# A change to a kernel

A Trainium2 kernel in raw Bass. Each change is traced through the code before it is run; then its result is given, and at the end why.

## The inputs

From the reference program:

~~~python
kernel_name = 'mk_gnn_resnorm_d4_gnn_r32_8c142a'
~~~

The reference program's inputs, by name, type and shape:

~~~text
x: float32 [3125, 256]
src: int32 [53125]
dst: int32 [53125]
edge_attr_3: float32 [53125, 3]
edge_type_16: int32 [53125]
L0_gnn_Wf: float32 [16, 256, 256]
L0_gnn_Wb: float32 [16, 256, 256]
L0_gnn_loop_weight: float32 [256, 256]
L0_gnn_forward_bias: float32 [256]
L0_gnn_backward_bias: float32 [256]
L0_gnn_self_bias: float32 [256]
L1_gnn_W: float32 [256, 256]
L1_gnn_a_src: float32 [8, 32]
L1_gnn_a_dst: float32 [8, 32]
L1_gnn_edge_W: float32 [256, 3]
L1_gnn_edge_b: float32 [256]
L1_gnn_bias: float32 [256]
L2_gnn_W1: float32 [256, 256]
L2_gnn_att_src1: float32 [1, 4, 64]
L2_gnn_att_dst1: float32 [1, 4, 64]
L2_gnn_b1: float32 [256]
L2_gnn_W2: float32 [256, 256]
L2_gnn_att_src2: float32 [1, 4, 64]
L2_gnn_att_dst2: float32 [1, 4, 64]
L2_gnn_b2: float32 [256]
L3_gnn_W: float32 [256, 256]
L3_gnn_a_src: float32 [8, 32]
L3_gnn_a_dst: float32 [8, 32]
L3_gnn_bias: float32 [256]
~~~

## The kernel

This version passes the check below. Parts that the changes do not touch are left out, as marked.

~~~python
from contextlib import ExitStack
import concourse.bass as bass
from concourse import mybir
ALU = mybir.AluOpType
ACT = mybir.ActivationFunctionType
AX = mybir.AxisListType
F32 = mybir.dt.float32
BF16 = mybir.dt.bfloat16
I32 = mybir.dt.int32
P = 128
NODES = 3125
EDGES = 53125
FEAT = 256
RELS = 16
WINDOWS = -(-NODES // P)
NODES_PAD = WINDOWS * P
CHUNK = 44
CHUNKS = 10
TILES = CHUNK * CHUNKS
assert EDGES // P + WINDOWS <= TILES
SCAN_ROWS = 11
SCAN_TILES = CHUNK // SCAN_ROWS
# ... lines 23 to 28 left out
QT = TILES // QUARTERS
SEG_ROWS = CHUNKS * SCAN_ROWS
ROW = 264
COLS = 266
NTC = 272
STEP = 4
TURNS = CHUNK // STEP
# ... lines 36 to 38 left out
C_IDENT, C_IOTA, C_ONES, C_BEFORE, C_WINOH, C_PART, C_WIN, C_TILE, C_ROW = 0, 128, 256, 384, 509, 534, 539, 540, 544
# ... lines 40 to 43 left out
    def done(self, instruction):
        instruction.then_inc(self.sem, 1)
        self.n += 1
    def settled(self, engine):
        if self.n or not isinstance(self.base, int):
            engine.wait_ge(self.sem, self.base + self.n)
# ... lines 50 to 62 left out
def group_edges(nc, tag, cst, d, dram, g):
    with ExitStack() as ctx:
        def sb(name, shape, dt=F32):
            return ctx.enter_context(nc.sbuf_tensor(f"{tag}_{name}", shape, dt))
# ... lines 67 to 70 left out
        lane_ps = [ctx.enter_context(nc.psum_tensor(f"{tag}_lane_ps{i}", [P, 512], F32)) for i in range(2)]
# ... lines 72 to 171 left out
                sp.dma_start(dram["tile_win"][way].rearrange("(q p) -> q p", q=QUARTERS),
                             g["tile_win4"][:, way, :]).then_inc(rows_in, 16)
            sp.wait_ge(rows_in, 32)
            sp.dma_start(g["tile_win"][:, :, :], dram["tile_win"].rearrange("(a w) t -> a w t", a=1)).then_inc(rows_in, 16)
# ... lines 176 to 190 left out
        def _(pe):
# ... lines 192 to 199 left out
            def lanes(n, views):
# ... lines 201 to 203 left out
                for q, v in enumerate(views):
                    k, m = v.shape[0], v.shape[1]
                    mm = pe.transpose(lane_ps[n % 2][0:m, q * QT:q * QT + k], v, cst[0:k, C_IDENT:C_IDENT + k])
# ... lines 207 to 358 left out
def project_relations(nc, tag, cst, d, dram, g):
    with ExitStack() as ctx:
        def sb(name, shape, dt=F32):
            return ctx.enter_context(nc.sbuf_tensor(f"{tag}_{name}", shape, dt))
# ... lines 363 to 367 left out
        xt_ps = [ctx.enter_context(nc.psum_tensor(f"{tag}_xt_ps{i}", [P, 512], F32)) for i in range(2)]
        out_ps = [ctx.enter_context(nc.psum_tensor(f"{tag}_out_ps{i}", [P, 512], F32)) for i in range(4)]
# ... lines 370 to 379 left out
        PAIRS = RELS
        AHEAD = 2
        block = ctx.enter_context(nc.Block())
        @block.sync
        def _(sp):
# ... lines 385 to 392 left out
            def store(w, par):
                for st in range(4):
                    way, half = st // 2, st % 2
# ... lines 396 to 418 left out
        def _(pe):
# ... lines 420 to 422 left out
            def body(w, par):
                pe.wait_ge(x_in[par], (w + (2 - par)) * 8)
                pe.wait_ge(xt_taken, w + 1)
                for k in range(2):
                    mm = pe.transpose(xt_ps[par][:, k * P:(k + 1) * P], xw[:, par, k * P:(k + 1) * P],
                                      cst[:, C_IDENT:C_IDENT + P])
                mm.then_inc(xt_done, 1)
                pe.wait_ge(xt_taken, w + 1 + AHEAD)
                for n in range(PAIRS):
                    way, r = n // 8, 2 * (n % 8)
                    pe.wait_ge(out_taken[n % 2], w * (PAIRS // 2) + n // 2 - 1 + AHEAD)
                    for k in range(2):
                        mm = pe.matmul(out_ps[n % 4][:, :], xt[:, par, k, :],
                                       w_sb[:, way, k, r:r + 2, :].rearrange("p r f -> p (r f)"),
                                       start=(k == 0), stop=(k == 1))
                    mm.then_inc(out_done, 1)
            each_window(pe, body)
        def take(eng, copy, lane):
            def body(w, par):
                for n in range(lane, PAIRS, 2):
                    st = n // 4
                    eng.wait_ge(out_done, (w + AHEAD) * PAIRS + n + 1)
                    if n % 4 < 2:
                        eng.wait_ge(stage_free[st], w + 1)
                    copy(stage[:, st, 2 * (n % 4):2 * (n % 4) + 2, :].rearrange("p r f -> p (r f)"),
                         out_ps[n % 4][:, :]).then_inc(out_taken[lane], 1)
            return body
        @block.vector
        def _(v):
            v.sem_inc(out_taken[0], AHEAD)
            each_window(v, take(v, v.tensor_copy, 0))
        @block.scalar
        def _(act):
            act.sem_inc(out_taken[1], AHEAD)
            act.sem_inc(xt_taken, AHEAD)
            odd_banks = take(act, act.copy, 1)
            def body(w, par):
                act.wait_ge(xt_done, w + 1 + AHEAD)
                act.wait_ge(out_done, (w + AHEAD - 1) * PAIRS)
                act.copy(xt[:, par, :, :].rearrange("p k e -> p (k e)"), xt_ps[par][:, 0:2 * P]).then_inc(xt_taken, 1)
                odd_banks(w, par)
            each_window(act, body)
def grouped_slots(nc, tag, cst, dram, g):
    with ExitStack() as ctx:
        def sb(name, shape, dt=F32):
            return ctx.enter_context(nc.sbuf_tensor(f"{tag}_{name}", shape, dt))
# ... lines 469 to 471 left out
        lane_ps = [ctx.enter_context(nc.psum_tensor(f"{tag}_lane_ps{i}", [P, 512], F32)) for i in range(2)]
# ... lines 473 to 482 left out
        def _(pe):
            pe.wait_ge(fields_made, 2 * QUARTERS)
            for i in range(2):
                for q in range(QUARTERS):
                    mm = pe.transpose(lane_ps[i][:, q * QT:(q + 1) * QT], field[:, i, q, :], cst[0:QT, C_IDENT:C_IDENT + QT])
                mm.then_inc(lanes_done, 1)
# ... lines 489 to 499 left out
def scan_tables(nc, tag, cst, dram, g):
    with ExitStack() as ctx:
        def sb(name, shape, dt=F32):
            return ctx.enter_context(nc.sbuf_tensor(f"{tag}_{name}", shape, dt))
# ... lines 504 to 511 left out
        last_ps = ctx.enter_context(nc.psum_tensor(f"{tag}_last_ps", [P, 512], F32))
# ... lines 513 to 520 left out
        def _(sp):
# ... lines 522 to 528 left out
            for way in range(2):
                sp.dma_start(dram["breaks"][way], brk_h[:, way, :]).then_inc(breaks_out, 16)
            sp.wait_ge(breaks_out, 32)
            for way, to in enumerate((g["break_f"], g["break_b"])):
                for h in range(8):
                    sp.dma_start(to[h * SCAN_ROWS:(h + 1) * SCAN_ROWS, :, :],
                                 dram["breaks"][way].rearrange("(k c) e -> c k e", c=SCAN_ROWS)).then_inc(breaks_in, 16)
            sp.wait_ge(breaks_in, 16 * 16)
        @block.tensor
        def _(pe):
# ... lines 539 to 542 left out
            for b in range(SCAN_TILES):
                mm = pe.transpose(last_ps[:, b * P:b * P + SEG_ROWS], last[:, b * P:(b + 1) * P], ident)
            mm.then_inc(turned, 1)
        @block.vector
        def _(v):
# ... lines 548 to 551 left out
            s.done(v.tensor_copy(g["slot_rows"][:, :], slots[:, :]))
            s.done(v.tensor_copy(g["pick_row"][:, :], cst[0:SEG_ROWS, C_IDENT:C_IDENT + SEG_ROWS]))
# ... lines 554 to 572 left out
            for b in range(SCAN_TILES):
                s.done(v.tensor_copy(
                    g["last"][:, :].rearrange("p (k c b) -> p (k c) b", c=SCAN_ROWS, b=SCAN_TILES)[:, :, b],
                    last_ps[:, b * P:b * P + SEG_ROWS]))
            s.settled(v)
def take_rows(gp, table, rows, cur, idx, free, ahead, landed, copied, width):
    def chunk(k, turn, half):
        gp.wait_ge(free, (k - 1) * CHUNK + ahead)
        gp.sem_inc(copied, 1)
        gp.tensor_copy(cur[:, half, :], idx[:, bass.ds(k * CHUNK, CHUNK)]).then_inc(copied, 1)
        gp.wait_ge(copied, (k + 1) * 3 - 1)
        gp.sem_inc(copied, 1)
        for j in range(CHUNK):
            gp.indirect_dma_start(out=rows[:, half, j, 0:width], out_offset=None, in_=table,
                                  in_offset=bass.IndirectOffsetOnAxis(ap=cur[:, half, j:j + 1], axis=0))\
                .then_inc(landed[half], 16)
    with gp.Fori(0, CHUNKS // 2) as i:
        for half in range(2):
            chunk(i * 2 + half, i, half)
def each_chunk(engine, body):
    with engine.Fori(0, CHUNKS // 2) as i:
# ... lines 594 to 601 stand in the diff
        cur = ctx.enter_context(nc.sbuf_tensor(f"{tag}_cur", [P, 2, CHUNK], I32))
        onehot = ctx.enter_context(nc.sbuf_tensor(f"{tag}_onehot", [P, 2, 2, P], F32))
        sum_ps = [ctx.enter_context(nc.psum_tensor(f"{tag}_sum_ps{i}", [P, 512], F32)) for i in range(STEP)]
        slot, idx = (g["dst_slot"], g["fwd_idx"]) if way == 0 else (g["src_slot"], g["bwd_idx"])
        landed = g["landed"][tag]
# ... lines 607 to 609 left out
        sum_made = sem("sum_made")
        sum_taken = sem("sum_taken")
        chunks_begun = sem("chunks_begun")
        AHEAD = 2 * CHUNK
        block = ctx.enter_context(nc.Block())
        @block.gpsimd
        def _(gp):
            take_rows(gp, dram[("rel_table_f", "rel_table_b")[way]], rows, cur, idx, sum_made, AHEAD, landed, copied, FEAT)
        @block.tensor
        def _(pe):
            pe.sem_inc(sum_made, AHEAD)
            pe.wait_ge(cleared, 2)
            def chunk(k, i, half):
                pe.wait_ge(landed[half], (i + 1) * (16 * CHUNK))
                pe.sem_inc(chunks_begun, 1)
                with pe.Fori(0, TURNS) as turn:
                    for j in range(STEP):
                        if j % 2 == 0:
                            pe.wait_ge(onehot_made, k * (2 * TURNS + 2) + turn * 2 + (j // 2 + 1))
                        pe.wait_ge(sum_taken, k * CHUNK + turn * STEP + (j + 1))
                        pe.matmul(sum_ps[j][:, 0:FEAT + 1], onehot[:, j // 2, j % 2, :],
                                  rows[:, half, bass.ds(turn * STEP + j, 1), 0:FEAT + 1].rearrange("p a f -> p (a f)"),
                                  start=True, stop=True).then_inc(sum_made, 1)
            each_chunk(pe, chunk)
        @block.vector
        def _(v):
            v.sem_inc(sum_taken, STEP)
            v.memset(acc[:, :, :], 0.0).then_inc(cleared, 1)
            v.memset(rows[:, :, :, FEAT:FEAT + 1], 1.0).then_inc(cleared, 1)
            v.wait_ge(cleared, 2)
            regs = [v.alloc_register(f"{tag}_v_window{j}") for j in range(STEP)]
# ... lines 641 to 645 left out
            def chunk(k, i, half):
                v.wait_ge(sum_made, k * CHUNK + AHEAD)
                for sub in range(2):
                    make(k * CHUNK, sub)
                with v.Fori(0, TURNS) as turn:
                    windows = tile_windows(v, regs, g["tile_win"], way, k * CHUNK + turn * STEP)
                    for sub in range(2):
                        v.wait_ge(sum_made, k * CHUNK + turn * STEP + (2 * sub + 2 + AHEAD))
                        make(k * CHUNK + turn * STEP + STEP, sub)
                        for j in (2 * sub, 2 * sub + 1):
                            v.wait_ge(sum_taken, k * CHUNK + turn * STEP + (j + STEP))
                            a = acc[:, bass.ds(windows[j], 1), 0:FEAT + 1].rearrange("p a f -> p (a f)")
                            v.tensor_tensor(a, a, sum_ps[j][:, 0:FEAT + 1], ALU.add).then_inc(sum_taken, 1)
# ... lines 659 to 661 left out
def finish(nc, tag, cst, kind, heads, d, dram, g, rows, acc, acc_b, nt, x_from, x_to, bias_name, out):
    D = FEAT // heads
    with ExitStack() as ctx:
        def sb(name, shape, dt=F32):
            return ctx.enter_context(nc.sbuf_tensor(f"{tag}_{name}", shape, dt))
# ... lines 667 to 677 left out
        ps = [ctx.enter_context(nc.psum_tensor(f"{tag}_fin_ps{i}", [P, 512], F32)) for i in range(4)]
# ... lines 679 to 712 left out
        if kind == "relations":
            @block.tensor
            def _(pe):
                pe.wait_ge(x_in, loads)
                for w in range(WINDOWS):
                    if w >= 2:
                        pe.wait_ge(turned_out, w - 1)
                    for k in range(2):
                        mm = pe.transpose(ps[w % 2][:, k * P:(k + 1) * P], x[:, w, k * P:(k + 1) * P],
                                          cst[:, C_IDENT:C_IDENT + P])
                    mm.then_inc(turned, 1)
# ... lines 724 to 726 left out
                    for k in range(2):
                        mm = pe.matmul(ps[2 + w % 2][:, 0:FEAT], xt[:, w % 2, k, :], loop_w[:, k, :],
                                       start=(k == 0), stop=(k == 1))
                    mm.then_inc(looped, 1)
# ... lines 731 to 751 left out
        def _(v):
# ... lines 753 to 757 left out
            if kind == "relations":
# ... lines 759 to 774 left out
                for w in range(WINDOWS):
                    v.wait_ge(looped, w + 1)
                    v.scalar_tensor_tensor(out=acc[:, w, 0:FEAT], in0=ps[2 + w % 2][:, 0:FEAT], scalar=2.0,
                                           in1=acc[:, w, 0:FEAT], op0=ALU.mult, op1=ALU.add).then_inc(loop_taken, 1)
# ... lines 779 to 840 left out
def project_nodes(nc, tag, cst, heads, self_edge, d, dram, nt, x_from, w_name, a_src_name, a_dst_name):
    D = FEAT // heads
    with ExitStack() as ctx:
        def sb(name, shape, dt=F32):
            return ctx.enter_context(nc.sbuf_tensor(f"{tag}_{name}", shape, dt))
# ... lines 846 to 852 left out
        xt_ps = [ctx.enter_context(nc.psum_tensor(f"{tag}_xt_ps{i}", [P, 512], F32)) for i in range(2)]
        h_ps = [ctx.enter_context(nc.psum_tensor(f"{tag}_h_ps{i}", [P, 512], F32)) for i in range(2)]
# ... lines 855 to 863 left out
        AHEAD = 2
        block = ctx.enter_context(nc.Block())
        @block.sync
        def _(sp):
            sp.dma_start(w_sb[:, :, 0:FEAT], d[w_name].rearrange("(k p) n -> p k n", p=P)).then_inc(w_in, 16)
            for i, name in enumerate((a_src_name, a_dst_name)):
                sp.dma_start(att[:, i, :], d[name].rearrange("(a f) -> a f", a=1).to_broadcast([P, FEAT])).then_inc(w_in, 16)
            def load(w, par):
                sp.wait_ge(xt_done, w + AHEAD - 1)
                sp.dma_start(xw[:, par, :], x_from[bass.ds(w * P, P), :]).then_inc(x_in[par], 16)
            def store(w, par):
                sp.wait_ge(h_taken, w + 1 + AHEAD)
                sp.dma_start(dram["nodes"][bass.ds(w * P, P), :],
                             nt[:, bass.ds(w, 1), 0:ROW].rearrange("p a f -> p (a f)")).then_inc(stored, 16)
# ... lines 878 to 886 left out
        def _(pe):
            pe.sem_inc(xt_done, AHEAD)
            pe.sem_inc(h_done, AHEAD)
            pe.wait_ge(w_ready, 1)
            def body(w, par):
                pe.wait_ge(x_in[par], (w + (2 - par)) * 8)
                pe.wait_ge(xt_taken, w + 1)
                for k in range(2):
                    mm = pe.transpose(xt_ps[par][:, k * P:(k + 1) * P], xw[:, par, k * P:(k + 1) * P],
                                      cst[:, C_IDENT:C_IDENT + P])
                mm.then_inc(xt_done, 1)
                pe.wait_ge(xt_taken, w + 1 + AHEAD)
                pe.wait_ge(h_taken, w + 1)
                for k in range(2):
                    mm = pe.matmul(h_ps[par][:, 0:NTC], xt[:, par, k, :], w_sb[:, k, :], start=(k == 0), stop=(k == 1))
                mm.then_inc(h_done, 1)
            each_window(pe, body)
        @block.scalar
        def _(act):
            act.sem_inc(xt_taken, AHEAD)
            def body(w, par):
                act.wait_ge(xt_done, w + 1 + AHEAD)
                act.wait_ge(h_done, w + 1)
                act.copy(xt[:, par, :, :].rearrange("p k e -> p (k e)"), xt_ps[par][:, 0:2 * P]).then_inc(xt_taken, 1)
            each_window(act, body)
        @block.vector
        def _(v):
            s = Steps(vec)
            v.sem_inc(h_taken, AHEAD)
# ... lines 916 to 921 left out
            for i in range(2):
                for k in range(2):
                    s.done(v.tensor_reduce(w_sb[:, k, FEAT + 8 * i:FEAT + 8 * i + heads],
                                           prod[:, i, k, :].rearrange("p (h d) -> p h d", h=heads), AX.X, ALU.add))
            s.settled(v)
            v.sem_inc(w_ready, 1)
            def body(w, par):
                v.wait_ge(h_done, w + 1 + AHEAD)
                v.tensor_scalar(nt[:, bass.ds(w, 1), :].rearrange("p a f -> p (a f)"), h_ps[par][:, 0:NTC],
                                1.0, None, ALU.mult).then_inc(h_taken, 1)
            each_window(v, body)
            if self_edge:
                v.wait_ge(h_taken, WINDOWS + AHEAD)
                s.done(v.tensor_tensor(own[:, :, :], nt[:, :, 256:260], nt[:, :, 264:268], ALU.add))
                s.settled(v)
                s.done(v.scalar_tensor_tensor(out=nt[:, :, 268:272], in0=own[:, :, :], scalar=0.2, in1=own[:, :, :],
                                              op0=ALU.mult, op1=ALU.max))
                s.settled(v)
def attention_edges(nc, tag, cst, kind, heads, d, dram, g, rows, acc, nt):
    D = FEAT // heads
    Q = heads * SCAN_ROWS
# ... lines 943 to 949 stand in the diff
        sem = phase_semaphores(nc, tag, ctx)
# ... lines 951 to 959 stand in the diff
        scan_b = sb("scan_b", [Q, SCAN_LEN])
        entry = sb("entry", [Q, 1])
        chain_in = sb("chain_in", [1, 2, heads, SCAN_ROWS + 1])
        chain = sb("chain", [1, 2, heads, SCAN_ROWS + 1])
        chain_row = sb("chain_row", [1, 2, Q])
# ... lines 965 to 967 left out
        first_col = sb("first_col", [P, 1])
        factor = sb("factor", [P, heads])
        turn_ps = [bank("turn_ps0"), bank("turn_ps1")]
        dst_ps = [bank("dst_ps0"), bank("dst_ps1")]
        attr_ps = [bank("attr_ps0"), bank("attr_ps1")]
# ... lines 973 to 978 stand in the diff
            attr_w = sb("attr_w", [4, FEAT])
            encoded = sb("encoded", [P, 2, 2 * FEAT])
            prod = sb("prod", [P, 2, FEAT])
# ... lines 982 to 989 stand in the diff
        spread = sem("spread")
        hot_t_made = sem("hot_t_made")
        dst_done = sem("dst_done")
        dst_taken = sem("dst_taken")
        weights_in = sem("weights_in")
        attr_in = [sem(f"attr_in{i}") for i in range(2)]
        enc_done = sem("enc_done")
        enc_out = sem("enc_out")
# ... lines 998 to 1013 left out
        hot_made = sem("hot_made")
        distances = sem("distances")
        parts_split = sem("parts_split")
        part_made = sem("part_made")
        weighted = sem("weighted")
        sum_made = sem("sum_made")
        sum_taken = sem("sum_taken")
        chunks_begun = sem("chunks_begun")
        AHEAD = 2 * CHUNK
        PAIRS = 2 * TURNS
        block = ctx.enter_context(nc.Block())
        if with_attr:
            @block.sync
            def _(sp):
                sp.dma_start(attr_w[0:3, :], d["L1_gnn_edge_W"]).then_inc(weights_in, 16)
                sp.dma_start(attr_w[3:4, :], d["L1_gnn_edge_b"].rearrange("(a f) -> a f", a=1)).then_inc(weights_in, 16)
                with sp.Fori(0, CHUNKS * TURNS) as turn:
                    for sub in range(2):
                        sp.wait_ge(enc_done, turn * 2 + (sub + 1))
                        sp.dma_start(attr[:, sub, :].rearrange("a (t e) -> a t e", e=P),
                                     dram["attrs"][:, bass.ds(turn * STEP + 2 * sub, 2), :]).then_inc(attr_in[sub], 16)
        @block.gpsimd
        def _(gp):
            take_rows(gp, dram["nodes"], rows, cur, g["src_idx"], sum_made, AHEAD, landed, copied, ROW)
        @block.tensor
        def _(pe):
            ident = cst[:, C_IDENT:C_IDENT + P]
            pe.sem_inc(sum_made, AHEAD)
            pe.sem_inc(dst_done, STEP)
            if with_attr:
                pe.sem_inc(enc_done, 2)
                pe.wait_ge(weights_in, 32)
# ... lines 1046 to 1100 stand in the diff
                    mm = pe.transpose(scan_ps[0:Q, b * P:(b + 1) * P], (top if own_edge else z)[:, b::SCAN_TILES], ident)
                mm.then_inc(z_turned, 1)
                pe.wait_ge(ends_ready, k * 2 + 1)
                pe.sem_inc(chunks_begun, 1)
                pe.matmul(small_ps[0:1, ROW_AT:ROW_AT + Q], scan_a[:, SCAN_LEN - 1:SCAN_LEN], ident[0:Q, 0:Q],
                          start=True, stop=True).then_inc(ends_row, 1)
                pe.wait_ge(entry_ready, k * 2 + 1)
                pe.sem_inc(chunks_begun, 1)
# ... lines 1109 to 1111 left out
                pe.matmul(dst_ps[1][:, FIRST_AT:FIRST_AT + 1], first_hot[:, :], ident[:, 0:1],
                          start=True, stop=True).then_inc(first_done, 1)
                pe.wait_ge(ends_ready, k * 2 + 2)
                pe.sem_inc(chunks_begun, 1)
# ... lines 1116 to 1119 left out
                pe.sem_inc(chunks_begun, 1)
                pe.matmul(dst_ps[1][:, FALL_AT:FALL_AT + heads], cst[0:1, C_ONES:C_ONES + P], fall[:, :],
                          start=True, stop=True)
                pe.matmul(small_ps[0:Q, COL_AT:COL_AT + 1], chain_row[:, 1, :], cst[0:1, C_ONES:C_ONES + 1],
                          start=True, stop=True).then_inc(entry_col, 1)
                pe.wait_ge(top_ready, k + 1)
                pe.sem_inc(chunks_begun, 1)
# ... lines 1127 to 1157 stand in the diff
                if with_attr:
                    with act.Fori(0, TURNS) as turn:
                        for sub in range(2):
# ... lines 1161 to 1167 stand in the diff
                act.wait_ge(entry_col, k * 2 + 2)
                act.activation(factor[:, :], dst_ps[1][:, FALL_AT:FALL_AT + heads], ACT.Exp,
                               scale=first_col[:, 0:1]).then_inc(factor_ready, 1)
# ... lines 1171 to 1184 stand in the diff
            v.memset(acc[:, :, :], 0.0).then_inc(cleared, 1)
            v.memset(chain_in[:, :, :, :], -BIG).then_inc(cleared, 1)
            v.memset(carried[:, :, :], -BIG).then_inc(cleared, 1)
            v.wait_ge(cleared, 3)
# ... lines 1189 to 1211 stand in the diff
                    v.wait_ge(dst_done, tile + (j + 1 + STEP))
                    v.wait_ge(enc_out, k * PAIRS + turn * 2 + (j // 2 + 3))
                    v.tensor_tensor(prod[:, j % 2, :], dst_ps[j % 2][:, 0:FEAT],
                                    encoded[:, j // 2, (j % 2) * FEAT:(j % 2 + 1) * FEAT], ALU.mult).then_inc(enc_used, 1)
                    v.wait_ge(enc_used, tile + (j + 1 + STEP))
                    v.tensor_reduce(part[:, j % 2, :], prod[:, j % 2, :].rearrange("p (h d) -> p h d", h=8),
                                    AX.X, ALU.add).then_inc(part_made, 1)
                    v.wait_ge(part_made, tile + (j + 1))
                    v.tensor_tensor(dst_part[:, bass.ds(turn * STEP + j, 1), :].rearrange("p a h -> p (a h)"),
                                    dst_ps[j % 2][:, ROW:NTC], part[:, j % 2, :], ALU.add).then_inc(dst_taken, 1)
            def chunk(k, i, half):
# ... lines 1223 to 1254 stand in the diff
                v.wait_ge(z_turned, k + 1)
                s.done(v.tensor_tensor_scan(scan_a[:, :], breaks, scan_ps[0:Q, :], -BIG, ALU.add, ALU.max))
                s.settled(v)
                v.sem_inc(ends_ready, 1)
                v.wait_ge(ends_row, k * 2 + 1)
                ends = small_ps[0:1, ROW_AT:ROW_AT + Q].rearrange("a (h c) -> a h c", h=heads)
                s.done(v.tensor_copy(chain_in[:, 0, :, 1:], ends))
                s.done(v.tensor_copy(chain_in[:, 0, :, 0], carried[:, half, :]))
                s.settled(v)
                s.done(v.tensor_tensor_scan(chain[:, 0, :, :].rearrange("a h c -> a (h c)"),
                                            g["chain_f"][:, bass.ds(k, 1), 0:heads, :].rearrange("a b h c -> a (b h c)"),
# ... lines 1266 to 1268 left out
                s.done(v.tensor_copy(carried[:, 1 - half, :], chain[:, 0, :, SCAN_ROWS]))
# ... lines 1270 to 1299 left out
                v.reg_load(regs[0], g["tile_win"][0:1, 0, bass.ds(k * CHUNK, 1)])
                window = v.snap(regs[0], min_val=0, max_val=WINDOWS - 1)
                v.wait_ge(factor_ready, k + 1)
                v.wait_ge(sum_taken, k * CHUNK + STEP)
# ... lines 1304 to 1310 left out
                s.done(v.tensor_copy(top[:, :].rearrange("p (q b) -> p b q", b=SCAN_TILES),
                                     small_ps[:, 0:SCAN_TILES * Q].rearrange("p (b q) -> p b q", b=SCAN_TILES)))
                s.settled(v)
                s.done(v.tensor_tensor(z[:, :], z[:, :], top[:, :], ALU.subtract))
                s.settled(v)
                v.sem_inc(less_top, 1)
                if own_edge:
                    lasts = g["last"][:, bass.ds(k * CHUNK, CHUNK)]
                    s.done(v.tensor_tensor(hr(rows[:, half, :, 260:264]), top[:, :].rearrange("p (h t) -> p h t", h=heads),
                                           lasts.unsqueeze(1).to_broadcast([P, heads, CHUNK]), ALU.mult))
                    s.done(v.tensor_scalar(rows[:, half, :, ROW:ROW + 1].rearrange("p t a -> p (t a)"), lasts, 1.0, None, ALU.mult))
                    s.settled(v)
                assert s.n == CHAIN, s.n
                v.wait_ge(weights_made, k + 1)
                def weigh(turn):
                    r = rows[:, half, bass.ds(turn * STEP, STEP), :]
                    v.tensor_tensor(r[:, :, 0:FEAT].rearrange("p t (h d) -> p t h d", h=heads),
# ... lines 1328 to 1348 stand in the diff
    for name, shape, dt in (("src_win", [EDGES], F32), ("places", [EDGES], I32), ("records", [TILES * P, 2], I32),
                            ("keys", [TILES + 2, P], F32), ("slots", [TILES, P], F32), ("attrs", [4, TILES, P], F32), ("tile_win", [2, TILES], I32),
                            ("breaks", [2, SEG_ROWS, SCAN_LEN], BF16), ("rel_table_f", [NODES_PAD * RELS, FEAT], F32),
                            ("rel_table_b", [NODES_PAD * RELS, FEAT], F32),
                            ("nodes", [NODES_PAD, ROW], F32), ("x1", [NODES_PAD, FEAT], F32),
                            ("x2", [NODES_PAD, FEAT], F32)):
        dram[name] = nc.dram_tensor(f"dram_{name}", shape, dt, kind="Internal").ap()
    with ExitStack() as ctx:
        def sb(name, shape, dt=F32):
            return ctx.enter_context(nc.sbuf_tensor(name, shape, dt))
        cst = sb("cst", [P, C_COLS])
# ... lines 1360 to 1364 left out
        g["tile_win"] = sb("tile_win", [1, 2, TILES], I32)
        with ExitStack() as relations:
# ... lines 1367 to 1374 left out
            rows = relations.enter_context(nc.sbuf_tensor("rel_rows", [P, 2, CHUNK, COLS], F32))
            acc = relations.enter_context(nc.sbuf_tensor("acc_f", [P, WINDOWS, COLS], F32))
# ... lines 1377 to 1387 left out
        g["slot_rows"] = sb("slot_rows", [SEG_ROWS, SCAN_LEN], BF16)
        g["pick_row"] = sb("pick_row", [SEG_ROWS, SEG_ROWS], BF16)
        if layers > 1:
            scan_tables(nc, 'scan', cst, dram, g)
        for n, (kind, heads, x_from, rest, x_to, w, a, b, bias) in enumerate((
# ... lines 1393 to 1398 left out
            with ExitStack() as layer:
                nt = layer.enter_context(nc.sbuf_tensor(f"nt{n}", [P, WINDOWS, NTC], F32))
                project_nodes(nc, f'nodes{n}', cst, heads, kind in ("self", "elu"), d, dram, nt, dram[x_from], w, a, b)
                acc = layer.enter_context(nc.sbuf_tensor(f"acc{n}", [P, WINDOWS, COLS], F32))
                rows = layer.enter_context(nc.sbuf_tensor(f"rows{n}", [P, 2, CHUNK, COLS], F32))
# ... lines 1404 to 1456 left out
~~~

## The check

Each version is built for the chip and then run in the instruction-level simulator with its race detector on. The run must end, and the outputs must be finite and agree with the reference within bounds. A version can fail by a data race, a semaphore race, a deadlock, NaN or inf, wrong values, a read of memory that it has not written, or a refusal by the build. The simulator fills memory that was never written with NaN and refuses most reads of bytes that still belong to an earlier tile.

## Change 1, to the kernel above

~~~diff
--- before.py
+++ after.py
@@ -594,8 +594,14 @@
         for half in range(2):
             body(i * 2 + half, i, half)
 def tile_windows(engine, regs, tile_win, way, tile):
-    engine.reg_load(regs, tile_win[0:1, way, bass.ds(tile, STEP)])
+    engine.reg_load(regs, tile_win[0:1, way, bass.ds(tile, len(regs))])
     return [engine.snap(r, min_val=0, max_val=WINDOWS - 1) for r in regs]
+def each_turn(engine, k, regs, tile_win, body):
+    with engine.Fori(0, TURNS // 2) as i:
+        windows = tile_windows(engine, regs, tile_win, 0, k * CHUNK + i * (2 * STEP))
+        for parity in range(2):
+            body(i * 2 + parity, parity, windows[parity * STEP:(parity + 1) * STEP], True)
+    body(TURNS - 1, 0, tile_windows(engine, regs[0:STEP], tile_win, 0, k * CHUNK + (TURNS - 1) * STEP), False)
 def relation_edges(nc, tag, cst, dram, g, rows, way, acc):
     with ExitStack() as ctx:
         sem = phase_semaphores(nc, tag, ctx)
@@ -943,7 +949,7 @@
     own_edge = kind in ("self", "elu")
     with_attr = kind == "edge"
     width = ROW + 1 if own_edge else FEAT + heads
-    CHAIN = 22 + (3 if own_edge else 0)
+    CHAIN = 22 + (3 if own_edge else 0) + (0 if with_attr else 3)
     with ExitStack() as ctx:
         def sb(name, shape, dt=F32):
             return ctx.enter_context(nc.sbuf_tensor(f"{tag}_{name}", shape, dt))
@@ -951,9 +957,9 @@
         def bank(name):
             return ctx.enter_context(nc.psum_tensor(f"{tag}_{name}", [P, 512], F32))
         cur = sb("cur", [P, 2, CHUNK], I32)
-        onehot = sb("onehot", [P, 2, 2, P])
+        onehot = sb("onehot", [P, 4, 2, P])
         hot_t = sb("hot_t", [P, 2, 2, P]) if with_attr else sb("hot_t", [P, CHUNK, P], BF16)
-        distance = sb("distance", [P, 2, 2, P])
+        distance = sb("distance", [P, 2, 2, P], BF16)
         z = sb("z", [P, heads * CHUNK])
         top = sb("top", [P, heads * CHUNK])
         scan_a = sb("scan_a", [Q, SCAN_LEN])
@@ -973,6 +979,8 @@
         scan_ps = bank("scan_ps")
         small_ps = bank("small_ps")
         sum_ps = [turn_ps[0], turn_ps[1], attr_ps[0], attr_ps[1]]
+        term_ps, spread_ps = [dst_ps[0], attr_ps[0], attr_ps[1]], [turn_ps[0], turn_ps[1], scan_ps]
+        TERM_TURNS = 4
         ROW_AT, COL_AT, FALL_AT, FIRST_AT = 352, 448, 456, 472
         if with_attr:
             attr = sb("attr", [4, 2, 2 * P])
@@ -982,8 +990,9 @@
             part = sb("part", [P, 2, 8])
             dst_part = sb("dst_part", [P, CHUNK, 8])
         else:
-            nt_part = sb("nt_part", [P, 3, WINDOWS, 8], BF16)
-            nt_rest = sb("nt_rest", [P, WINDOWS, 8])
+            nt_part = sb("nt_part", [P, WINDOWS, 3, 8], BF16)
+            terms = sb("terms", [P, CHUNK, 8]) if own_edge else top[:, :].rearrange("p (t h) -> p t h", h=8)
+            nt_rest = terms[:, 0:WINDOWS, :]
         landed = g["landed"][tag]
         copied = sem("copied")
         cleared = sem("cleared")
@@ -1046,55 +1055,67 @@
             else:
                 pe.wait_ge(parts_split, 5)
             pe.wait_ge(cleared, 1)
-            regs = [pe.alloc_register(f"{tag}_pe_window{j}") for j in range(STEP)]
-            def spread_slots(k, turn, sub):
+            regs = [pe.alloc_register(f"{tag}_pe_window{j}") for j in range(3 * STEP)]
+            def spread_pair(k, turn, sub):
                 pe.wait_ge(hot_t_made, k * PAIRS + turn * 2 + (sub + 1))
                 pe.sem_inc(chunks_begun, 1)
                 pe.matmul(turn_ps[sub][:, 0:2 * P],
                           g["pick_row"][:, bass.ds(k * TURNS + turn, 1)].to_broadcast([SEG_ROWS, P]),
                           g["slot_rows"][:, sub * 2 * P:(sub + 1) * 2 * P], start=True, stop=True).then_inc(spread, 1)
-                if with_attr:
-                    pe.wait_ge(attr_in[sub], (k * TURNS + turn + 1) * 16)
-                    pe.wait_ge(enc_out, k * PAIRS + turn * 2 + (sub + 1))
-                    for jj in range(2):
-                        mm = pe.matmul(attr_ps[sub][:, jj * FEAT:(jj + 1) * FEAT],
-                                       attr[:, sub, jj * P:(jj + 1) * P], attr_w[:, :], start=True, stop=True)
-                    mm.then_inc(enc_done, 1)
-            def destinations(k, turn, sub, windows):
-                pe.wait_ge(hot_t_made, k * PAIRS + turn * 2 + (sub + 3))
-                if not with_attr:
-                    pe.sem_inc(chunks_begun, 1)
+                pe.wait_ge(attr_in[sub], (k * TURNS + turn + 1) * 16)
+                pe.wait_ge(enc_out, k * PAIRS + turn * 2 + (sub + 1))
                 for jj in range(2):
-                    j = 2 * sub + jj
-                    if with_attr:
-                        pe.wait_ge(dst_taken, k * CHUNK + turn * STEP + (j + 3))
-                        mm = pe.matmul(dst_ps[jj][:, 0:NTC], hot_t[:, sub, jj, :],
-                                       nt[:, bass.ds(windows[j], 1), :].rearrange("p a f -> p (a f)"),
-                                       start=True, stop=True)
-                    else:
-                        for part in range(3):
-                            mm = pe.matmul(dst_ps[0][:, bass.ds((turn * STEP + j) * 8, 8)],
-                                           hot_t[:, bass.ds(turn * STEP + j, 1), :].rearrange("p a n -> p (a n)"),
-                                           nt_part[:, part, bass.ds(windows[j], 1), :].rearrange("p a f -> p (a f)"),
-                                           start=part == 0, stop=part == 2)
-                    mm.then_inc(dst_done, 1)
-            def destination_turn(k, turn, more):
-                windows = tile_windows(pe, regs, g["tile_win"], 0, k * CHUNK + turn * STEP)
+                    mm = pe.matmul(attr_ps[sub][:, jj * FEAT:(jj + 1) * FEAT],
+                                   attr[:, sub, jj * P:(jj + 1) * P], attr_w[:, :], start=True, stop=True)
+                mm.then_inc(enc_done, 1)
+            def destination_rows(k):
+                def turn_rows(turn, parity, windows, more):
+                    for sub in range(2):
+                        pe.wait_ge(hot_t_made, k * PAIRS + turn * 2 + (sub + 3))
+                        for jj in range(2):
+                            j = 2 * sub + jj
+                            pe.wait_ge(dst_taken, k * CHUNK + turn * STEP + (j + 3))
+                            pe.matmul(dst_ps[jj][:, 0:NTC], hot_t[:, sub, jj, :],
+                                      nt[:, bass.ds(windows[j], 1), :].rearrange("p a f -> p (a f)"),
+                                      start=True, stop=True).then_inc(dst_done, 1)
+                        if more:
+                            spread_pair(k, turn + 1, sub)
                 for sub in range(2):
-                    if more and not with_attr:
-                        spread_slots(k, turn + 1, sub)
-                    destinations(k, turn, sub, windows)
-                    if more and with_attr:
-                        spread_slots(k, turn + 1, sub)
+                    spread_pair(k, 0, sub)
+                each_turn(pe, k, regs[0:2 * STEP], g["tile_win"], turn_rows)
+            def spread_turn(k, turn, bank, order):
+                pe.wait_ge(hot_t_made, k * TURNS + order)
+                pe.sem_inc(chunks_begun, 1)
+                pe.matmul(spread_ps[bank][:, :],
+                          g["pick_row"][:, bass.ds(k * TURNS + turn, 1)].to_broadcast([SEG_ROWS, P]),
+                          g["slot_rows"][:, :], start=True, stop=True).then_inc(spread, 1)
+            def destination_terms(k):
+                def one_round(i, banks, spread_next):
+                    windows = [tile_windows(pe, regs[b * STEP:(b + 1) * STEP], g["tile_win"], 0,
+                                            k * CHUNK + i * STEP + b * (TERM_TURNS * STEP)) for b in range(banks)]
+                    for b in range(banks):
+                        if b < spread_next:
+                            spread_turn(k, i + (1 + b * TERM_TURNS), b, i * 3 + (b + 4))
+                        pe.wait_ge(hot_t_made, k * TURNS + i * 3 + (b + 4))
+                        pe.sem_inc(chunks_begun, 1)
+                        for j in range(STEP):
+                            pe.matmul(term_ps[b][:, bass.ds((i * STEP + j) * 24, 24)],
+                                      hot_t[:, bass.ds((i + b * TERM_TURNS) * STEP + j, 1), :].rearrange("p a n -> p (a n)"),
+                                      nt_part[:, bass.ds(windows[b][j], 1), :, :].rearrange("p a n f -> p (a n f)"),
+                                      start=True, stop=True).then_inc(dst_done, 1)
+                for b in range(3):
+                    spread_turn(k, b * TERM_TURNS, b, b + 1)
+                with pe.Fori(0, TERM_TURNS - 2) as i:
+                    one_round(i, 3, 3)
+                one_round(TERM_TURNS - 2, 3, 2)
+                one_round(TERM_TURNS - 1, 2, 0)
             def chunk(k, i, half):
                 pe.wait_ge(sum_taken, k * CHUNK + STEP)
-                if not with_attr:
+                if with_attr:
+                    destination_rows(k)
+                else:
                     pe.wait_ge(z_ready, k + 1)
-                for sub in range(2):
-                    spread_slots(k, 0, sub)
-                with pe.Fori(0, TURNS - 1) as turn:
-                    destination_turn(k, turn, True)
-                destination_turn(k, TURNS - 1, False)
+                    destination_terms(k)
                 pe.wait_ge(z_ready, k + 2)
                 pe.sem_inc(chunks_begun, 1)
                 for b in range(SCAN_TILES):
@@ -1127,31 +1148,37 @@
                 for b in range(SCAN_TILES):
                     mm = pe.transpose(small_ps[:, b * Q:(b + 1) * Q], scan_b[:, b * P:(b + 1) * P], ident[0:Q, 0:Q])
                 mm.then_inc(top_turned, 1)
-                with pe.Fori(0, TURNS) as turn:
+                def sums(turn, parity):
                     pe.wait_ge(weighted, k * TURNS + turn + 1)
                     for j in range(STEP):
                         if j % 2 == 0:
-                            pe.wait_ge(hot_made, k * PAIRS + turn * 2 + (j // 2 + 1))
+                            pe.wait_ge(hot_made, k * PAIRS + turn * 2 + (j // 2 + 3))
                         pe.wait_ge(sum_taken, k * CHUNK + turn * STEP + (j + 1))
-                        pe.matmul(sum_ps[j][:, 0:width], onehot[:, j // 2, j % 2, :],
+                        pe.matmul(sum_ps[j][:, 0:width], onehot[:, 2 * parity + j // 2, j % 2, :],
                                   rows[:, half, bass.ds(turn * STEP + j, 1), 0:width].rearrange("p a f -> p (a f)"),
                                   start=True, stop=True).then_inc(sum_made, 1)
+                with pe.Fori(0, TURNS // 2) as pair:
+                    for parity in range(2):
+                        sums(pair * 2 + parity, parity)
+                sums(TURNS - 1, 0)
             each_chunk(pe, chunk)
         @block.scalar
         def _(act):
+            act.sem_inc(hot_made, 2)
             if with_attr:
                 act.sem_inc(enc_out, 2)
-            def make_hot(k, turn):
+            def make_hot(k, turn, parity):
                 for sub in range(2):
-                    act.wait_ge(sum_made, k * CHUNK + turn * STEP + (2 * sub + AHEAD - 2))
+                    act.wait_ge(hot_made, k * PAIRS + turn * 2 + (sub + 1))
                     act.sem_inc(chunks_begun, 1)
                     for jj in range(2):
                         act.activation(distance[:, sub, jj, :], cst[:, C_IOTA:C_IOTA + P], ACT.Abs, scale=-1.0,
                                        bias=g["dst_slot"][:, bass.ds(k * CHUNK + turn * STEP + (2 * sub + jj), 1)])\
                             .then_inc(distances, 1)
                 for sub in range(2):
+                    act.wait_ge(sum_made, k * CHUNK + turn * STEP + (2 * sub + AHEAD - 6))
                     act.wait_ge(distances, k * CHUNK + turn * STEP + (2 * sub + 2))
-                    act.activation(onehot[:, sub, :, :].rearrange("p a n -> p (a n)"),
+                    act.activation(onehot[:, 2 * parity + sub, :, :].rearrange("p a n -> p (a n)"),
                                    distance[:, sub, :, :].rearrange("p a n -> p (a n)"), ACT.Relu, scale=-1.0,
                                    bias=cst[:, C_ONES:C_ONES + 1]).then_inc(hot_made, 1)
             def chunk(k, i, half):
@@ -1161,7 +1188,8 @@
                             act.wait_ge(enc_done, k * PAIRS + turn * 2 + (sub + 3))
                             act.wait_ge(enc_used, k * CHUNK + turn * STEP + (2 * sub + 2))
                             act.activation(encoded[:, sub, :], attr_ps[sub][:, :], ACT.Relu).then_inc(enc_out, 1)
-                make_hot(k, 0)
+                act.wait_ge(sum_made, k * CHUNK + AHEAD)
+                make_hot(k, 0, 0)
                 act.wait_ge(first_done, k + 1)
                 act.copy(first_col[:, :], dst_ps[1][:, FIRST_AT:FIRST_AT + 1]).then_inc(first_out, 1)
                 act.wait_ge(first_out, k + 1)
@@ -1171,14 +1199,15 @@
                 act.wait_ge(less_top, k + 1)
                 act.activation(rows[:, half, :, FEAT:FEAT + heads].rearrange("p t h -> p h t"),
                                z[:, :].rearrange("p (h t) -> p h t", h=heads), ACT.Exp).then_inc(weights_made, 1)
-                with act.Fori(1, TURNS) as turn:
-                    make_hot(k, turn)
+                with act.Fori(0, TURNS // 2) as pair:
+                    make_hot(k, pair * 2 + 1, 1)
+                    make_hot(k, pair * 2 + 2, 0)
             each_chunk(act, chunk)
         @block.vector
         def _(v):
             v.sem_inc(sum_taken, STEP)
             v.sem_inc(z_ready, 1)
-            v.sem_inc(hot_t_made, 2)
+            v.sem_inc(hot_t_made, 2 if with_attr else 3)
             if with_attr:
                 v.sem_inc(dst_taken, STEP)
                 v.sem_inc(enc_used, STEP)
@@ -1189,23 +1218,23 @@
             if not with_attr:
                 left = nt[:, :, ROW:NTC]
                 for n in range(3):
-                    v.tensor_copy(nt_part[:, n, :, :], left).then_inc(parts_split, 1)
+                    v.tensor_copy(nt_part[:, :, n, :], left).then_inc(parts_split, 1)
                     if n < 2:
                         v.wait_ge(parts_split, 2 * n + 1)
-                        v.tensor_tensor(nt_rest[:, :, :], left, nt_part[:, n, :, :], ALU.subtract).then_inc(parts_split, 1)
+                        v.tensor_tensor(nt_rest[:, :, :], left, nt_part[:, :, n, :], ALU.subtract).then_inc(parts_split, 1)
                         v.wait_ge(parts_split, 2 * n + 2)
                         left = nt_rest[:, :, :]
-            regs = [v.alloc_register(f"{tag}_v_window{j}") for j in range(STEP)]
+            regs = [v.alloc_register(f"{tag}_v_window{j}") for j in range(2 * STEP)]
             slot = g["dst_slot"]
             def make_hot_t(k, turn, sub):
                 v.wait_ge(spread, k * PAIRS + turn * 2 + (sub + 1))
-                if with_attr:
-                    v.wait_ge(dst_done, k * CHUNK + turn * STEP + (2 * sub + 2))
-                    to = hot_t[:, sub, :, :].rearrange("p a n -> p (a n)")
-                else:
-                    to = hot_t[:, bass.ds(turn * STEP + 2 * sub, 2), :].rearrange("p a n -> p (a n)")
-                v.tensor_scalar(to, turn_ps[sub][:, 0:2 * P], cst[:, C_ROW:C_ROW + 1], None, ALU.is_equal)\
-                    .then_inc(hot_t_made, 1)
+                v.wait_ge(dst_done, k * CHUNK + turn * STEP + (2 * sub + 2))
+                v.tensor_scalar(hot_t[:, sub, :, :].rearrange("p a n -> p (a n)"), turn_ps[sub][:, 0:2 * P],
+                                cst[:, C_ROW:C_ROW + 1], None, ALU.is_equal).then_inc(hot_t_made, 1)
+            def turn_hot_t(k, i, bank):
+                v.wait_ge(spread, k * TURNS + i * 3 + (bank + 1))
+                v.tensor_scalar(hot_t[:, bass.ds((i + bank * TERM_TURNS) * STEP, STEP), :].rearrange("p a n -> p (a n)"),
+                                spread_ps[bank][:, :], cst[:, C_ROW:C_ROW + 1], None, ALU.is_equal).then_inc(hot_t_made, 1)
             def edge_logits(k, turn, sub):
                 tile = k * CHUNK + turn * STEP
                 for j in (2 * sub, 2 * sub + 1):
@@ -1223,32 +1252,47 @@
                 s = Steps(vec, k * CHAIN)
                 zh = z[:, :].rearrange("p (h t) -> p h t", h=heads)
                 hr = lambda a: a.rearrange("p t h -> p h t")
-                v.wait_ge(dst_done, k * CHUNK + STEP)
-                for sub in range(2):
-                    make_hot_t(k, 0, sub)
-                with v.Fori(0, TURNS - 1) as turn:
-                    for sub in range(2):
-                        if with_attr:
-                            edge_logits(k, turn, sub)
-                        make_hot_t(k, turn + 1, sub)
                 if with_attr:
                     for sub in range(2):
+                        make_hot_t(k, 0, sub)
+                    def logits(turn):
+                        for sub in range(2):
+                            edge_logits(k, turn, sub)
+                            make_hot_t(k, turn + 1, sub)
+                    with v.Fori(0, TURNS // 2) as pair:
+                        for parity in range(2):
+                            logits(pair * 2 + parity)
+                    for sub in range(2):
                         edge_logits(k, TURNS - 1, sub)
+                else:
+                    v.wait_ge(dst_done, k * CHUNK + STEP)
+                    v.sem_inc(chunks_begun, 1)
+                    with v.Fori(0, TERM_TURNS - 1) as i:
+                        for bank in range(3):
+                            turn_hot_t(k, i, bank)
+                    for bank in range(2):
+                        turn_hot_t(k, TERM_TURNS - 1, bank)
                 v.tensor_scalar(first_hot[:, :], cst[:, C_IOTA:C_IOTA + P], slot[:, bass.ds(k * CHUNK, 1)], None,
                                 ALU.is_equal).then_inc(first_ready, 1)
                 v.wait_ge(landed[half], (i + 1) * (16 * CHUNK))
                 if with_attr:
                     v.wait_ge(dst_taken, (k + 1) * CHUNK + STEP)
-                    terms = dst_part[:, :, :]
+                    term = dst_part[:, :, :]
                 else:
                     v.wait_ge(dst_done, (k + 1) * CHUNK + STEP)
-                    terms = dst_ps[0][:, 0:CHUNK * 8].rearrange("p (t h) -> p t h", h=8)
-                s.done(v.tensor_tensor(zh, hr(rows[:, half, :, FEAT:FEAT + heads]), hr(terms[:, :, 0:heads]), ALU.add))
+                    for bank in range(3):
+                        tiles = min(TERM_TURNS * STEP, CHUNK - bank * TERM_TURNS * STEP)
+                        s.done(v.tensor_reduce(terms[:, bank * TERM_TURNS * STEP:bank * TERM_TURNS * STEP + tiles, :],
+                                               term_ps[bank][:, 0:tiles * 24].rearrange("p (t n h) -> p t h n", n=3, h=8),
+                                               AX.X, ALU.add))
+                    s.settled(v)
+                    term = terms[:, :, :]
+                s.done(v.tensor_tensor(zh, hr(rows[:, half, :, FEAT:FEAT + heads]), hr(term[:, :, 0:heads]), ALU.add))
                 s.settled(v)
                 s.done(v.scalar_tensor_tensor(out=z[:, :], in0=z[:, :], scalar=0.2, in1=z[:, :], op0=ALU.mult, op1=ALU.max))
                 s.settled(v)
                 if own_edge:
-                    s.done(v.tensor_tensor(top[:, :].rearrange("p (h t) -> p h t", h=heads), zh, hr(terms[:, :, 4:8]), ALU.max))
+                    s.done(v.tensor_tensor(top[:, :].rearrange("p (h t) -> p h t", h=heads), zh, hr(term[:, :, 4:8]), ALU.max))
                     s.settled(v)
                 v.sem_inc(z_ready, 1)
                 breaks = g["break_f"][0:Q, bass.ds(k, 1), :].rearrange("q a e -> q (a e)")
@@ -1328,21 +1372,17 @@
                                     r[:, :, 0:FEAT].rearrange("p t (h d) -> p t h d", h=heads),
                                     r[:, :, FEAT:FEAT + heads].unsqueeze(3).to_broadcast([P, STEP, heads, D]),
                                     ALU.mult).then_inc(weighted, 1)
-                def turn_sums(turn, weigh_next):
-                    windows = tile_windows(v, regs, g["tile_win"], 0, k * CHUNK + turn * STEP)
+                def turn_sums(turn, parity, windows, more):
                     tile = k * CHUNK + turn * STEP
-                    if weigh_next:
+                    if more:
                         weigh(turn + 1)
-                    for sub in range(2):
-                        v.wait_ge(sum_made, tile + (2 * sub + 2 + AHEAD))
-                        for j in (2 * sub, 2 * sub + 1):
-                            v.wait_ge(sum_taken, tile + (j + STEP))
-                            a = acc[:, bass.ds(windows[j], 1), 0:width].rearrange("p a f -> p (a f)")
-                            v.tensor_tensor(a, a, sum_ps[j][:, 0:width], ALU.add).then_inc(sum_taken, 1)
+                    for j in range(STEP):
+                        v.wait_ge(sum_made, tile + (j + 1 + AHEAD))
+                        v.wait_ge(sum_taken, tile + (j + STEP))
+                        a = acc[:, bass.ds(windows[j], 1), 0:width].rearrange("p a f -> p (a f)")
+                        v.tensor_tensor(a, a, sum_ps[j][:, 0:width], ALU.add).then_inc(sum_taken, 1)
                 weigh(0)
-                with v.Fori(0, TURNS - 1) as turn:
-                    turn_sums(turn, True)
-                turn_sums(TURNS - 1, False)
+                each_turn(v, k, regs, g["tile_win"], turn_sums)
             each_chunk(v, chunk)
 def build(nc, d, out, layers=5):
     dram = {}
~~~

### Trace

1. The hunks in order.
 - `tile_windows` loads `len(regs)` windows. The new `each_turn` walks 5 pairs of turns and then turn 10.
 - `CHAIN` grows by 3 without attributes.
 - `onehot` goes from 2 to 4 buffers, and `distance` becomes BF16.
 - `term_ps` (dst_ps[0], attr_ps[0], attr_ps[1]) and `spread_ps` (turn_ps[0], turn_ps[1], scan_ps) are named.
 - `nt_part` is reordered to [window, part, 8]. `terms` is new storage or a view of `top`, and `nt_rest` is its first 25 rows.
 - PE has 12 registers, `destination_rows` and `destination_terms`, and paired sums with parity.
 - ScalarE gets a two-deep `make_hot`, with `hot_made` seeded by 2.
 - VectorE gets `turn_hot_t`, a loop of paired logits, three reduces, and sums through `each_turn`.

2. Turn coverage, TURNS = 11. `each_turn` gives i=0: turns 0,1; i=4: turns 8,9 with windows from tile k*44+32 to +39; then turn 10 with `regs[0:STEP]`, tiles 40..43. `more` is True for 0..9, so `weigh(turn + 1)` and `spread_pair(k, turn + 1, sub)` reach 10. ScalarE does turn 0, then `pair * 2 + 1` and `pair * 2 + 2`, which are 1..10 with parity 1,0. PE sums use parity 0 on even turns and on 10, so writer and reader agree.

3. Is a `distance` buffer overwritten while the Relu still reads it? Its guard is now `hot_made >= k*22 + 2*turn + sub + 1`. With the seed of 2, Relu (T-1, sub) brings the count to 2+2(T-1)+sub+1 = 2T+sub+1, which equals the wait. Turn 0 of chunk 0 asks 1 and 2, and the seed meets both. PE asks 2T+3 and 2T+4, which are Relu T's sub 0 and sub 1.

4. Is a `onehot` buffer overwritten before its matmul finishes? At T=2, sub 0, the last users are tiles 0 and 1, so `sum_made` must be 88+44k+2. The wait is 44k+8+88-6, the same number. At a chunk change, turn 10 and the next turn 0 both use parity 0, so two turns back would not be enough there. `act.wait_ge(sum_made, k * CHUNK + AHEAD)` closes that: all 44 earlier sums are complete. Turn 1 last shared its buffer with turn 9 of the earlier chunk, covered by the same line.

5. Can BF16 lose a distance? The slots are compared with iota 0..127, and whole numbers to 256 are exact in BF16. A larger distance still rounds to above 1, where Relu(1-d) is 0. Values survive.

6. `destination_terms`, no attributes. Initial spreads are turns 0,4,8 into banks 0,1,2. Rounds 0 and 1 spread 1,5,9 and 2,6,10; round 2 spreads 3,7; round 3 none. That makes 3+6+2 = 11 spreads. VectorE runs rounds 0..2 with 3 banks and then 2, 11 in all, waiting `spread` i*3+bank+1 in the same order.

7. Bank reuse of `spread_ps`. Compare (i,b) brings `hot_t_made` to 3+11k+3i+b+1 = 11k+3i+b+4. PE waits exactly that before the next spread into bank b and before using `hot_t`. The initial waits of 11k+1 and 11k+2 do not reach the last reads of banks 0 and 1, which are counts 11k+2 and 11k+3. Is this open? It is not: PE's own round 3 waited for 13 and 14 relative to the previous chunk's 11(k-1), which are 11k+2 and 11k+3.

8. Do the shared banks collide? `scan_ps` held the transposes read by VectorE's scan; turn_ps and attr_ps held sums. `pe.wait_ge(sum_taken, k * CHUNK + STEP)` precedes every spread and needs all earlier additions, which follow the scan on VectorE with `settled` behind it. During the terms PE writes term banks while VectorE reads spread banks, which are disjoint. The reduces wait `dst_done >= (k+1)*44+4`, the full count. Sums return to attr_ps only after `weighted`, issued after the reduces' `s.settled(v)`. Reads of these banks by left-out lines cannot be checked.

9. Term shapes. Bank columns run (i*4+j)*24, at most 15*24+24 = 384. Bank 2 has 44-32 = 12 tiles, all written in rounds 0..2. Every matmul is `start=True, stop=True` on its own columns. The Trainium skill's PSUM page says `first_mm` clears bits and leaves data, so neighbours keep their results. The sum of three parts moves to a fp32 `tensor_reduce` over n with view [P,t,8,3], a legal PSUM read on VectorE. Both operands are BF16.

10. `terms` as a view of `top`: for this kind PE transposes `z`, not `top`, and VectorE fills `top` only after z has been made from `term`. `nt_rest` is last read by the third split copy, the fifth increment; PE waits `parts_split` 5, and the reduces wait on PE. The view needs heads = 8 to give 44 rows; with 4 heads it would give 22 rows, too few for 25. The own-edge kinds, which use four-wide columns, get separate storage. The table of heads for the remaining kind is left out.

11. `CHAIN`: three `s.done` on the reduces match +3, and `assert s.n == CHAIN` agrees.

12. With attributes, the chunk-start `dst_done` wait is gone. `make_hot_t` at turn 0 waits 44k+2 and 44k+4, exactly the ends of tiles 41 and 43 of the earlier chunk under the seed of 4. `hot_t` is protected. `turn_ps` is ordered by `spread` and, against old sums, by PE's `sum_taken` wait.

13. Could a cycle form? PE round 0 needs compares (0,b), whose spreads were issued first. ScalarE turn 0 needs only earlier sums. VectorE weighs turn T+1 before waiting on sums T, and ScalarE turn T needs sums T-2. Every chain points backwards.

14. Resources. With attributes SBUF changes by +2048-1024 = +1024 bytes; for own-edge by +1024+1408-800 = +1632; otherwise +224. The total cannot be formed. PE registers rise from 4 to 12 per attention phase and `reg_load` takes up to 8; the Trainium skill does not state a register limit.

15. No printed line fails. The riskiest new access is the `onehot` reuse across the chunk boundary, closed by `act.wait_ge(sum_made, k * CHUNK + AHEAD)`. What remains is a build refusal over heads, registers or space, which the printed lines do not show. The forecast is that the version passes.

Verdict before the run: it passes the check (chance of passing: 77 in 100).

### Result

The version deadlocked.

~~~text
DeadlockException: Deadlock detected!
simulate(): machine quiescent with 6 timeline(s) still parked — deadlock:
  Core 0: PE waits for DVE, DVE waits for PL, PL waits for PE.
  The program has branches, so an instruction said to be still to come may never run.
  Core 0: PE is stuck at I-9370 (EventSemaphore, just before kernel.py:1122): att1_z_ready (Sem129) is 1 and must be >= 2. DVE I-10937 (EventSemaphore, just before kernel.py:1300) would add 1, but comes 11 instructions after I-19937, where DVE is stuck; 1 more instruction would add to it.
  Core 0: DVE is stuck at I-19937 (FusedRegOps, just before kernel.py:1285): att1_landed0 (Sem110) is 704 and must be >= 2112. PL I-8442 (DMACopy, kernel.py:586) adds 16 on each pass of its loop, and PL is stuck in that loop at I-8424; 43 more instructions would add to it.
  Core 0: PL is stuck at I-8424 (EventSemaphore, just before kernel.py:582): att1_sum_made (Sem148) is 88 and must be >= 132. PE I-9437 (Matmult, kernel.py:1157) would add 1, but comes 28 instructions after I-9370, where PE is stuck; 23 more instructions would add to it.
  Core 0: ACT is stuck at I-10486 (TensorCopy, kernel.py:1194): att1_first_done (Sem136) is 0 and must be >= 1. PE I-9386 (Matmult, kernel.py:1133) would add 1, but comes 10 instructions after I-9370, where PE is stuck; 1 more instruction would add to it.
  ... the rest is left out
~~~

## Trying a fix

VectorE is stuck on `att1_landed0` at 704, needing 2112. Its line is `v.wait_ge(landed[half], (i + 1) * (16 * CHUNK))`, where 16 * 44 = 704, so `i` stands for 2 although only the first chunk of half 0 has landed. The parameter `i` of VectorE's `chunk(k, i, half)` was rebound by the change's `with v.Fori(0, TERM_TURNS - 1) as i:`, whose last pass is 2. `k` keeps the outer index. VectorE therefore never makes z: PE waits on `att1_z_ready`, GpSimd on `att1_sum_made` 132 for chunk 2, ScalarE on `att1_first_done`. The repair must keep the outer `i` for the landed wait, so the inner loop needs its own name. PE's rounds and `each_turn` bind `i` in functions of their own; no other printed loop rebinds it. The message's tail is cut.

~~~diff
--- before.py
+++ after.py
@@ -1268,7 +1268,7 @@
                     v.wait_ge(dst_done, k * CHUNK + STEP)
                     v.sem_inc(chunks_begun, 1)
-                    with v.Fori(0, TERM_TURNS - 1) as i:
+                    with v.Fori(0, TERM_TURNS - 1) as term_round:
                         for bank in range(3):
-                            turn_hot_t(k, i, bank)
+                            turn_hot_t(k, term_round, bank)
                     for bank in range(2):
                         turn_hot_t(k, TERM_TURNS - 1, bank)
~~~

With its own name for the loop index, the first chunk's wait asks for 704, which has landed, and later chunks ask for their own counts. VectorE then makes z and releases PE, GpSimd and ScalarE. The patch adds no storage, semaphore count or instruction. The build has already accepted the space and registers. What remains is a race or wrong value in the later reduces or paired sums, or a wrong value in the edge layer, hidden so far; the counts recomputed for them agree, so passing is likely. Chance of passing: 86 in 100.

The patched version passed the check.

The run confirms that the rebound name was the fault and the check finds no other failure behind it; the patched version was not run on a chip. The patch cures the fault: the `landed` wait again counts the outer trips. It adds no wait and gives up no overlap and no part of the change. The printed lines show no second place to mend.

## Why change 1 failed

A Python name rebound inside a function keeps its new value until it is bound again or the function ends, and a `with ... as` target rebinds a parameter like any assignment. The rule is Python's. Before the change the inner loop was `as turn`, which left the outer trip alone. The program itself waits for an unreachable count, so a chip would hang too (not run).

The trace in hindsight. Step 13 is wrong: "Every chain points backwards." It looked at PE's rounds, ScalarE's turns and VectorE's weighing, and never substituted a number into `landed`. Step 6 walked the very loop that binds `i`, yet checked only its trips and its `spread` waits. No step visited the `landed` wait as a line whose `i` had changed.

The printed kernel and the diff together show all of it: the parameter, the new `as i`, and the later use in the same function.

Step 15's "No printed line fails" is false for the same reason: the `landed` wait is printed and fails. The step then placed the remaining risk in the build, which accepted the kernel. The `spread` counts of step 6 and the `onehot` parity of step 2 hold and play no part in this failure.

To carry over. When a change adds a loop inside a function, compare the new loop variable with the function's parameters and its other local names, and recompute each later use of a shared name, a wait or an index alike, with the rebound value.
